# Cross-attention softmax stage: probability transposes split into two row halves packed over three PSUM banks, exponentials regrouped, and weighting matmuls moved later in the TensorE order

A Trainium2 kernel in raw Bass, reviewed for correctness before it was run.

## The reference

~~~python
import numpy as np
import jax
import jax.numpy as jnp
def _softmax(x, axis=-1):
    return jax.nn.softmax(x, axis=axis)
def _gelu(x):
    return jax.nn.gelu(x, approximate=True)
def _silu(x):
    return jax.nn.silu(x)
def _sigmoid(x):
    return jax.nn.sigmoid(x)
def _layernorm(x, axis=-1, eps=1e-05):
    m = jnp.mean(x, axis=axis, keepdims=True)
    v = jnp.var(x, axis=axis, keepdims=True)
    return (x - m) / jnp.sqrt(v + eps)
def _scatter_add(tgt, idx, src, axis=0):
    return tgt.at[idx].add(src)
def _segment_sum(src, seg, n):
    return jax.ops.segment_sum(src, seg, n)
kernel_name = 'mk_flamingo_gated_d1_seqx_r4_bd5774'
def setup_inputs(seed: int=0):
    np.random.seed(seed)
    _w = jnp.asarray
    def _rec_inputs():
        import jax
        import jax.numpy as jnp
        _rk = jax.random.key(seed)
        x = 0.0003765 + 1 * jax.random.normal(jax.random.fold_in(_rk, 1), (32, 112, 256), jnp.float32)
        _lenS = 112 - jax.random.randint(jax.random.fold_in(_rk, 7), (32,), 0, max(1, 112 // 4) + 1, jnp.int32)
        _lenS2 = 375 - jax.random.randint(jax.random.fold_in(_rk, 8), (32,), 0, max(1, 375 // 4) + 1, jnp.int32)
        _ctx_1024P = jax.random.normal(jax.random.fold_in(_rk, 11), (32, 16, 256), jnp.float32)
        _ctx_1024c = jax.random.dirichlet(jax.random.fold_in(_rk, 511), 0.3 * jnp.ones((16,), jnp.float32), (32, 375))
        _ctx_1024t = jnp.einsum('bsk,bkd->bsd', _ctx_1024c, _ctx_1024P)
        _ctx_1024t = _ctx_1024t * jax.lax.rsqrt(jnp.mean(jnp.square(_ctx_1024t)) + 1e-12) * 0.953939
        ctx_1024 = -0.000292821 + 1.00034 * (_ctx_1024t + 0.3 * jax.random.normal(jax.random.fold_in(_rk, 611), (32, 375, 256), jnp.float32))
        _validS = jnp.arange(112)[None, :] < _lenS[:, None]
        _validS2 = jnp.arange(375)[None, :] < _lenS2[:, None]
        _causal = jnp.tril(jnp.ones((112, 112), dtype=bool))
        mask_1x1xSxS2_fk1 = jnp.where(jnp.broadcast_to(_validS2[0:1, None, None, :], (1, 1, 112, 375)), 1.0, 0.0).astype(jnp.float32)
        _g = jax.random.normal(jax.random.fold_in(_rk, 9001), (2, 1), jnp.float32)
        _g = jnp.sign(_g) * jnp.maximum(jnp.abs(_g), 1.0) + (_g == 0) * 1.0
        g_xattn = _g[0]
        g_ffn = _g[1]
        return (x, ctx_1024, mask_1x1xSxS2_fk1, g_xattn, g_ffn)
    x, ctx_1024, mask_1x1xSxS2_fk1, g_xattn, g_ffn = _rec_inputs()
    def _L0_xattn_setup():
        import jax, jax.numpy as jnp
        import numpy as np
        B, S, E, H = (2, 512, 256, 16)
        D = E // H
        def _split_heads(x):
            b, s, _ = x.shape
            return x.reshape(b, s, H, D).transpose(0, 2, 1, 3)
        key = jax.random.key(seed)
        ks = jax.random.split(key, 12)
        scale = 1.0 / np.sqrt(E)
        inp = {'v': jax.random.normal(ks[0], (B, S, E), jnp.float32), 'k': jax.random.normal(ks[1], (B, S, E), jnp.float32), 'q': jax.random.normal(ks[2], (B, S, E), jnp.float32), 'mask': jnp.triu(jnp.ones((S, S), jnp.float32), k=1)[None, None, :, :], 'wq': jax.random.normal(ks[3], (E, E), jnp.float32) * scale, 'bq': jnp.zeros((E,), jnp.float32), 'wk': jax.random.normal(ks[4], (E, E), jnp.float32) * scale, 'bk': jnp.zeros((E,), jnp.float32), 'wv': jax.random.normal(ks[5], (E, E), jnp.float32) * scale, 'bv': jnp.zeros((E,), jnp.float32), 'wo': jax.random.normal(ks[6], (E, E), jnp.float32) * scale, 'bo': jnp.zeros((E,), jnp.float32)}
        return inp
    _L0_xattn_all = _L0_xattn_setup()
    _L0_xattn_in = {k: v for k, v in _L0_xattn_all.items() if k in ('wq', 'bq', 'wk', 'bk', 'wv', 'bv', 'wo', 'bo')}
    del _L0_xattn_all
    def _L0_ffn_setup():
        import jax, jax.numpy as jnp
        import numpy as np
        B, T, DIM = (2, 512, 256)
        H, DH, E, K = (16, 64, 8, 2)
        key = jax.random.key(seed)
        ks = jax.random.split(key, 7)
        s = 0.02
        return {'x': jax.random.normal(ks[0], (B, T, DIM), jnp.float32), 'Wq': jax.random.normal(ks[1], (H, DH, DIM), jnp.float32) * s, 'Wk': jax.random.normal(ks[2], (H, DH, DIM), jnp.float32) * s, 'Wv': jax.random.normal(ks[3], (E, DH, DIM), jnp.float32) * s, 'Ws': jax.random.normal(ks[4], (H, E, DIM), jnp.float32) * s, 'Wd': jax.random.normal(ks[5], (H, E, DIM), jnp.float32) * s, 'Wo': jax.random.normal(ks[6], (E, DIM, DH), jnp.float32) * s}
    _L0_ffn_all = _L0_ffn_setup()
    _L0_ffn_in = {k: v for k, v in _L0_ffn_all.items() if k in ('Wq', 'Wk', 'Wv', 'Ws', 'Wd', 'Wo')}
    del _L0_ffn_all
    return {'x': x, 'ctx_1024': ctx_1024, 'mask_1x1xSxS2_fk1': mask_1x1xSxS2_fk1, 'g_xattn': g_xattn, 'g_ffn': g_ffn, 'L0_xattn_wq': _L0_xattn_in['wq'], 'L0_xattn_bq': _L0_xattn_in['bq'], 'L0_xattn_wk': _L0_xattn_in['wk'], 'L0_xattn_bk': _L0_xattn_in['bk'], 'L0_xattn_wv': _L0_xattn_in['wv'], 'L0_xattn_bv': _L0_xattn_in['bv'], 'L0_xattn_wo': _L0_xattn_in['wo'], 'L0_xattn_bo': _L0_xattn_in['bo'], 'L0_ffn_Wq': _L0_ffn_in['Wq'], 'L0_ffn_Wk': _L0_ffn_in['Wk'], 'L0_ffn_Wv': _L0_ffn_in['Wv'], 'L0_ffn_Ws': _L0_ffn_in['Ws'], 'L0_ffn_Wd': _L0_ffn_in['Wd'], 'L0_ffn_Wo': _L0_ffn_in['Wo']}
def reference(x, ctx_1024, mask_1x1xSxS2_fk1, g_xattn, g_ffn, L0_xattn_wq, L0_xattn_bq, L0_xattn_wk, L0_xattn_bk, L0_xattn_wv, L0_xattn_bv, L0_xattn_wo, L0_xattn_bo, L0_ffn_Wq, L0_ffn_Wk, L0_ffn_Wv, L0_ffn_Ws, L0_ffn_Wd, L0_ffn_Wo):
    import jax
    import jax.numpy as jnp
    def _L0_xattn_ref(v, k, q, mask, wq, bq, wk, bk, wv, bv, wo, bo):
        import jax, jax.numpy as jnp
        import numpy as np
        B, S, E, H = (2, 512, 256, 16)
        D = E // H
        def _split_heads(x):
            b, s, _ = x.shape
            return x.reshape(b, s, H, D).transpose(0, 2, 1, 3)
        qh = _split_heads(q @ wq + bq)
        kh = _split_heads(k @ wk + bk)
        vh = _split_heads(v @ wv + bv)
        logits = jnp.einsum('bhqd,bhkd->bhqk', qh, kh) / jnp.sqrt(jnp.float32(D))
        logits = logits + mask * -1000000000.0
        attn = jax.nn.softmax(logits, axis=-1)
        out = jnp.einsum('bhqk,bhkd->bhqd', attn, vh)
        out = out.transpose(0, 2, 1, 3).reshape(q.shape[0], -1, E)
        return out @ wo + bo
    def _L0_ffn_ref(x, Wq, Wk, Wv, Ws, Wd, Wo):
        import jax, jax.numpy as jnp
        import numpy as np
        B, T, DIM = (2, 512, 256)
        H, DH, E, K = (16, 64, 8, 2)
        scale = DH ** (-0.5)
        q = jnp.einsum('btc,hdc->bhtd', x, Wq)
        k = jnp.einsum('btc,hdc->bhtd', x, Wk)
        gate_v = jnp.einsum('btc,hec->bthe', x, Ws)
        w, sel = jax.lax.top_k(gate_v, K)
        wsig = jax.nn.sigmoid(w)
        oh = jax.nn.one_hot(sel, E, dtype=x.dtype)
        mix_v = jnp.einsum('bthk,bthke->bthe', wsig, oh)
        proj_v = jnp.einsum('btc,edc->bted', x, Wv)
        v = jnp.einsum('bthe,bted->bhtd', mix_v, proj_v)
        scores = jnp.einsum('bhid,bhjd->bhij', q * scale, k)
        probs = jax.nn.softmax(scores, axis=-1)
        attn = jnp.einsum('bhij,bhjd->bihd', probs, v)
        gate_o = jnp.einsum('btc,hec->bthe', x, Wd)
        _, sel_o = jax.lax.top_k(gate_o, K)
        mask_o = jax.nn.one_hot(sel_o, E, dtype=x.dtype).sum(axis=3)
        res = jnp.einsum('bthe,bthd,efd->bthf', mask_o, attn, Wo)
        return res.sum(axis=2)
    x = x + jnp.tanh(g_xattn[0]) * _L0_xattn_ref(ctx_1024, ctx_1024, _layernorm(x, axis=-1), mask_1x1xSxS2_fk1, L0_xattn_wq, L0_xattn_bq, L0_xattn_wk, L0_xattn_bk, L0_xattn_wv, L0_xattn_bv, L0_xattn_wo, L0_xattn_bo)
    x = x + jnp.tanh(g_ffn[0]) * _L0_ffn_ref(_layernorm(x, axis=-1), L0_ffn_Wq, L0_ffn_Wk, L0_ffn_Wv, L0_ffn_Ws, L0_ffn_Wd, L0_ffn_Wo)
    return x
_drawn_inputs = setup_inputs
def setup_inputs(seed=0):
    import zlib
    import numpy as np
    out = dict(_drawn_inputs(seed))
    spreads = {'L0_xattn_bq': (0.0, 0.354),
     'L0_xattn_bk': (0.0, 0.8),
     'L0_xattn_bv': (0.0, 0.1),
     'L0_xattn_bo': (0.0, 0.1)}
    factors = {'L0_ffn_Wq': 8.0, 'L0_ffn_Wk': 8.0}
    for name, (base, spread) in spreads.items():
        noise = np.random.default_rng([zlib.crc32(name.encode()), seed]).standard_normal(out[name].shape)
        drawn = base * np.exp(spread * noise) if base else spread * noise
        out[name] = jnp.asarray(drawn.astype(out[name].dtype))
    for name, factor in factors.items():
        out[name] = (out[name] * factor).astype(out[name].dtype)
    return out
~~~

## The kernel before

This version passed the check below.

Parts that the change does not touch are left out, as marked.

~~~python
from contextlib import ExitStack
import concourse.bass as bass
from concourse import mybir
F32 = mybir.dt.float32
BF16 = mybir.dt.bfloat16
ALU = mybir.AluOpType
ACT = mybir.ActivationFunctionType
AXX = mybir.AxisListType.X
P = 128
PSUM_BANK = 512
LN_EPS = 1e-5
MASK_SCALE = -1e9
LEAST = -3.0e38
PARTS = 3
Q_COPIES = 5
STACKED = ((0, 3, 1), (3, 3, 2), (6, 2, 0))
def wait_all(eng, met, *waits):
    waits = [(sem, n if isinstance(n, int) else eng.to_reg(n)) for sem, n in waits]
    eng.wait_ge(met, 1)
    for sem, n in waits:
        eng.wait_ge(sem, n)
def load_ctx(sp, z, c, rows, p):
    full = (z.KC - 1) * P
    sp.dma_start(c.ctx_in[:, p, 0:z.KC - 1, :], rows[0:full].rearrange("(k p) e -> p k e", p=P)).then_inc(c.ctx_loaded[p], 16)
    sp.dma_start(c.ctx_in[0:z.KL, p, z.KC - 1, :], rows[full:z.S2]).then_inc(c.ctx_loaded[p], 16)
def flat(ap):
    return ap.rearrange("a s e -> (a s) e")
# ... lines 28 to 41 left out
def prepare(nc, z, d, c):
    B, S, E, EC = z.B, z.S, z.E, z.EC
    SMALL = 5
    with ExitStack() as ctx:
        sb = lambda name, shape: ctx.enter_context(nc.sbuf_tensor(name, shape, F32))
        sem = lambda name: ctx.enter_context(nc.semaphore(name))
# ... lines 48 to 50 left out
        psum_bias = ctx.enter_context(nc.psum_tensor("p_bias", [P, 2, EC], F32))
# ... lines 52 to 57 left out
        def _(sp):
# ... lines 59 to 66 left out
            sp.dma_start(c.bo[:, :], row(d.bo).to_broadcast([S, E])).then_inc(small_loaded, 16)
            sp.dma_start(c.bv[:, :], row(d.bv).to_broadcast([z.KP, E])).then_inc(small_loaded, 16)
            sp.dma_start(c.maskb[:, :], d.mask.rearrange("a b s k -> (a b s) k")).then_inc(small_loaded, 16)
            sp.wait_ge(c.ctx_cleared, 1)
# ... lines 71 to 80 left out
        def _(pool):
            pool.memset(c.ident[:, :], 0.0).then_inc(zeroed, 1)
            pool.memset(c.tok16[:, :], 1.0).then_inc(zeroed, 1)
            pool.memset(c.tok8[:, :], 1.0).then_inc(zeroed, 1)
            pool.wait_ge(zeroed, 3)
            pool.memset(c.ctx_in[:, :, z.KC - 1, :], 0.0).then_inc(c.ctx_cleared, 1)
            steps = 0
            def keep(t, compare, fill, base, pattern, mult):
# ... lines 89 to 92 left out
                pool.wait_ge(consts_ready, steps)
            keep(c.ident[:, :], ALU.not_equal, 1.0, 0, [[-1, P]], 1)
            for t, base, pattern, width in (
                (c.tok16[:, :], 0, [[-z.X, 16]], z.X),
# ... lines 97 to 101 left out
        def _(dve):
# ... lines 103 to 115 left out
            dve.tensor_copy(c.bk[:, :], psum_bias[:, 1, :]).then_inc(bias_done, 1)
        @block.tensor
        def _(pe):
            pe.wait_ge(consts_ready, 5)
            pe.wait_ge(permuted, 3)
            for n in range(2):
                for t in range(EC):
                    last = nc.tensor.transpose(psum_bias[:, n, t:t + 1], bias_row[:, n, t * P:(t + 1) * P], c.ident[0:1, 0:1])
            last.then_inc(bias_turned, 1)
def weight_turns(z, c):
# ... lines 126 to 131 left out
    turns.append((3, [c.wg_in[:, k, e * P:(e + 1) * P] for e in range(z.EC) for k in range(2)],
                  c.wgT[:, :, :].rearrange("p e n -> p (e n)")))
    for m in range(0, z.X // 2, 2):
        turns.append((3, [c.wo_in[:, f, 2 * (m + k):2 * (m + k) + 2, :].rearrange("p e d -> p (e d)")
                          for k in range(2) for f in range(z.EC)],
                      c.wo2T[:, m:m + 2, :].rearrange("p e f -> p (e f)")))
    return turns
def cross(nc, z, d, c):
    B, S, E, EC, H, G, KC, KP, S2, D = z.B, z.S, z.E, z.EC, z.H, z.G, z.KC, z.KP, z.S2, z.D
    NG = H // G
    STACK_LOADS = 16 * 2 * len(STACKED)
    VW = 32
    with ExitStack() as ctx:
        sb = lambda name, shape, dt=F32: ctx.enter_context(nc.sbuf_tensor(name, shape, dt))
        ps = lambda name, shape: ctx.enter_context(nc.psum_tensor(name, shape, F32))
        sem = lambda name: ctx.enter_context(nc.semaphore(name))
        ctx_in, ctx_loaded = c.ctx_in, c.ctx_loaded
        SK = KC * KP
        ctxT = sb("ctxT", [P, 2, EC, SK])
        k32, k_rest = sb("k32", [P, EC, S2]), sb("k_rest", [P, EC, S2])
        k_parts = sb("k_parts", [P, 2, PARTS, EC, S2], BF16)
        K_stack = sb("K_stack", [P, 2, H, S2], BF16)
        Q_stack = sb("Q_stack", [P, 2, H, S], BF16)
        V = sb("V", [KP, 2, KC, H, VW])
        raw = sb("raw", [S, 2, G, S2])
        neg_max = sb("neg_max", [S, 2, G])
        shifted = sb("shifted", [S, 2, G, SK])
        probsT = sb("probsT", [KP, 2, KC, G * S])
        headsT = sb("headsT", [P, NG * S])
        recip = sb("recip", [S, H])
        heads = sb("heads", [S, H, D])
        outT = sb("outT", [P, EC, S])
        minus_half = sb("minus_half", [S, 1])
        stats, moments = sb("stats", [S, 6]), sb("moments", [S, 2])
        var_eps, rstd = sb("var_eps", [S, 1]), sb("rstd", [S, 1])
        xn, xnT = sb("xn", [S, E]), sb("xnT", [P, EC, S])
        q32, q_rest = sb("q32", [P, EC, S]), sb("q_rest", [P, EC, S])
        q_parts = sb("q_parts", [P, PARTS, EC, S], BF16)
        bank_s = [ps(f"bank_s{i}", [P, PSUM_BANK]) for i in range(2)]
        bank_t = ps("bank_t", [P, KC, PSUM_BANK])
        bank_o = ps("bank_o", [P, PSUM_BANK])
        bank_ab = ps("bank_ab", [P, 2, PSUM_BANK])
# ... lines 174 to 180 left out
        half_set = sem("half_set")
        stats_done, moments_done, eps_added, rstd_done, xn_done, xbias_done = (
            sem(n) for n in ("stats_done", "moments_done", "eps_added", "rstd_done", "xn_done", "xbias_done"))
        xt_ready, xt_copied, q_ready, q_copied = sem("xt_ready"), sem("xt_copied"), sem("q_ready"), sem("q_copied")
        q_rest_done, q_second, q_split = sem("q_rest_done"), sem("q_second"), sem("q_split")
        q_stored = [sem(f"q_stored{i}") for i in range(2)]
        wt_ready, wt_copied = sem("wt_ready"), [sem(f"wt_copied{i}") for i in range(2)]
        turns, turn_banks = weight_turns(z, c), [bank_s[0], bank_s[1], bank_o]
        q_dram = nc.dram_tensor("q_dram", (B, Q_COPIES, E, S), BF16).ap()
        k_dram = nc.dram_tensor("k_dram", (B, PARTS, E, S2), BF16).ap()
        scores_ready, scores_read, shift_done = sem("scores_ready"), sem("scores_read"), sem("shift_done")
        turned, exp_done, pv_done = sem("turned"), sem("exp_done"), sem("pv_done")
        headsT_copied, heads_ready, recip_done, heads_done = sem("headsT_copied"), sem("heads_ready"), sem("recip_done"), sem("heads_done")
        outT_ready, outT_copied, y_ready, x_done = sem("outT_ready"), sem("outT_copied"), sem("y_ready"), sem("x_done")
        block = ctx.enter_context(nc.Block())
        def batches(eng, body):
            body(0, 0, 0, True, True, False)
            body(1, 1, 0, False, True, False)
            for b in range(2, B - 2):
                body(b, b % 2, b // 2, False, True, False)
            body(B - 2, 0, B // 2 - 1, False, False, False)
            body(B - 1, 1, B // 2 - 1, False, False, True)
        @block.sync
        def _(sp):
            def load(b, p):
                load_ctx(sp, z, c, flat(d.ctx[bass.ds(b, 1)]), p)
            def exchange(b, p, i):
# ... lines 208 to 212 left out
                sp.dma_start(by_partition(q_dram[bass.ds(b, 1), PARTS:Q_COPIES]), q_parts[:, 0:Q_COPIES - PARTS, :, :]).then_inc(q_stored[p], 16)
                if not (isinstance(b, int) and b < 2):
                    sp.wait_ge(scores_ready, H * (b - 1))
                sp.wait_ge(k_stored[p], 16 * i + 16)
# ... lines 217 to 223 left out
            def load_x(g):
                if g == 1:
                    sp.wait_ge(wt_ready, len(turns))
                first = g * z.GX
                sp.dma_start(c.X[0:S, first:first + z.GX, :], d.x[first:first + z.GX].rearrange("b s e -> s b e")).then_inc(c.x_loaded[g], 16)
# ... lines 229 to 250 left out
            for p in range(2):
                body(B - 4 + p, p, B // 2 - 2, False)
        @block.tensor
        def _(pe):
            def transposes(b, i, p):
                pe.wait_ge(ctx_loaded[p], 32 * i + 32)
                start = isinstance(b, int) and b < 2
                if not start:
                    pe.wait_ge(v_copied, 2 * (b - 1))
                if not (start and b == 0):
                    pe.wait_ge(q_copied, (EC + 1) * b)
                for e in range(EC):
                    for k in range(KC):
                        last = nc.tensor.transpose(bank_ab[:, e, k * KP:(k + 1) * KP],
                                                   ctx_in[:, p, k, e * P:(e + 1) * P], c.ident[0:KP, 0:KP])
                last.then_inc(ctxT_ready, 1)
            def keys(b, p, t):
                if t == 0:
                    pe.wait_ge(ctxT_copied, b + 1)
                for e in range(EC):
                    last = nc.tensor.matmul(bank_ab[:, t, 0:S2], c.wk[:, e, t * P:(t + 1) * P], ctxT[:, p, e, 0:S2],
                                            start=(e == 0), stop=(e == EC - 1))
                last.then_inc(k_ready, 1)
            def turn_x(b):
                pe.wait_ge(xn_done, b + 1)
                for e in range(EC):
                    last = nc.tensor.transpose(bank_ab[:, 0, e * S:(e + 1) * S], xn[:, e * P:(e + 1) * P], c.ident[0:S, 0:S])
                last.then_inc(xt_ready, 1)
            def queries(b):
                pe.wait_ge(xt_copied, b + 1)
                for t in range(EC):
                    for e in range(EC):
                        last = nc.tensor.matmul(bank_ab[:, 0, t * S:(t + 1) * S], c.wq[:, e, t * P:(t + 1) * P], xnT[:, e, :],
                                                start=(e == 0), stop=(e == EC - 1))
                last.then_inc(q_ready, 1)
            def values(p, k, start=False):
                dst = bank_t[0:KP, k, 0:E] if start else bank_ab[0:KP, k // 2, (k % 2) * E:(k % 2 + 1) * E]
                for e in range(EC):
                    last = nc.tensor.matmul(dst, ctxT[:, p, e, k * KP:(k + 1) * KP],
                                            c.wv[:, e, :], start=(e == 0), stop=(e == EC - 1))
                return last
            def scores(b, p, i, h, first):
                if h == 0:
                    pe.wait_ge(stack_loaded[p], STACK_LOADS * i + STACK_LOADS)
                if not (first and h < 2):
                    pe.wait_ge(scores_read, H * b + h - 1)
                nc.tensor.matmul(bank_s[h % 2][0:S, 0:S2], Q_stack[:, p, h, :], K_stack[:, p, h, :],
                                 start=True, stop=True).then_inc(scores_ready, 1)
            def turn(b, g, first):
                pe.wait_ge(shift_done, H * b + G * g + G)
                for k in range(KC):
                    if not (first and g == 0):
                        pe.wait_ge(exp_done, KC * (NG * b + g - 1) + k + 1)
                    for j in range(G):
                        last = nc.tensor.transpose(bank_t[0:KP, k, j * S:(j + 1) * S],
                                                   shifted[:, g % 2, j, k * KP:(k + 1) * KP], c.ident[0:S, 0:S])
                    last.then_inc(turned, 1)
            def weigh(b, p, g, first):
                if g == 0:
                    pe.wait_ge(v_copied, 2 * b + 2)
                    if first:
                        pe.wait_ge(v_set, 1)
                    else:
                        pe.wait_ge(headsT_copied, b)
                for k in range(KC):
                    pe.wait_ge(exp_done, KC * (NG * b + g) + k + 1)
                    for j in range(G):
                        last = nc.tensor.matmul(bank_o[j * VW:(j + 1) * VW, g * S:(g + 1) * S], V[:, p, k, G * g + j, :],
                                                probsT[:, g % 2, k, j * S:(j + 1) * S], start=(k == 0), stop=(k == KC - 1))
                last.then_inc(pv_done, 1)
            def heads_back(b):
                pe.wait_ge(headsT_copied, b + 1)
                for g in range(NG):
                    last = nc.tensor.transpose(bank_ab[0:S, 0, g * P:(g + 1) * P], headsT[:, g * S:(g + 1) * S], c.ident[:, :])
                last.then_inc(heads_ready, 1)
            def heads_turn(b):
                pe.wait_ge(heads_done, b + 1)
                flat_heads = heads[:, :, :].rearrange("s h d -> s (h d)")
                for e in range(EC):
                    last = nc.tensor.transpose(bank_ab[:, 1, e * S:(e + 1) * S], flat_heads[:, e * P:(e + 1) * P], c.ident[0:S, 0:S])
                last.then_inc(outT_ready, 1)
            def project(b):
                pe.wait_ge(outT_copied, b + 1)
                for e in range(EC):
                    last = nc.tensor.matmul(bank_ab[0:S, 1, 0:E], outT[:, e, :], c.wo[:, e, :], start=(e == 0), stop=(e == EC - 1))
                last.then_inc(y_ready, 1)
            def body(b, p, i, first, ahead, last):
                back, front = not first, not last
                S_ = lambda *hs: [scores(b, p, i, h, first) for h in hs]
                S_(0, 1)
                if back:
                    turn(b - 1, NG - 1, False)
                S_(2)
                if ahead:
                    transposes(b + 2, i + 1, p)
                S_(3)
                if back:
                    weigh(b - 1, 1 - p, NG - 1, False)
                S_(4)
                if ahead:
                    keys(b + 2, p, 0)
                S_(5)
                turn(b, 0, first)
                S_(6, 7)
                if ahead:
                    keys(b + 2, p, 1)
                weigh(b, p, 0, first)
                if back:
                    if ahead:
                        pe.wait_ge(k_copied, 2 * (EC * (b + 2) + 1))
                    heads_back(b - 1)
                S_(8)
                turn(b, 1, False)
                S_(9)
                if ahead:
                    pe.wait_ge(k_copied, 2 * EC * (b + 3))
                if back:
                    heads_turn(b - 1)
                S_(10)
                if front:
                    values(1 - p, 0)
                    values(1 - p, 1).then_inc(va_ready, 1)
                S_(11)
                weigh(b, p, 1, False)
                S_(12)
                if back:
                    project(b - 1)
                S_(13)
                turn(b, 2, False)
                if ahead:
                    pe.wait_ge(v_copied, 2 * b + 3)
                    turn_x(b + 2)
                S_(14, 15)
                if front:
                    if back:
                        pe.wait_ge(x_done, b)
                    values(1 - p, 2).then_inc(vb_ready, 1)
                if ahead:
                    queries(b + 2)
                weigh(b, p, 2, False)
            def turn_weights(*numbers):
                for n in numbers:
                    load, srcs, _ = turns[n]
                    if n == 0 or load != turns[n - 1][0]:
                        pe.wait_ge(c.weights_loaded[load], 16 * (4 if load == 3 else 1))
                    if n >= 3:
                        pe.wait_ge(wt_copied[(n - 3) % 2], (n - 3) // 2 + 1)
                    for k, src in enumerate(srcs):
                        last = nc.tensor.transpose(turn_banks[n % 3][:, k * P:(k + 1) * P], src, c.ident[:, :])
                    last.then_inc(wt_ready, 1)
            transposes(0, 0, 0)
            keys(0, 0, 0)
# ... lines 403 to 413 left out
            keys(1, 1, 0)
            keys(1, 1, 1)
            turn_weights(4, 5)
            pe.wait_ge(k_copied, 4 * EC)
            turn_x(1)
            turn_weights(6)
            queries(1)
            turn_weights(*range(7, len(turns)))
            for n in range(2):
                pe.wait_ge(wt_copied[n], (len(turns) + 1 - n) // 2)
            pe.wait_ge(v_copied, 2)
            batches(pe, body)
            turn(B - 1, NG - 1, False)
            weigh(B - 1, 1, NG - 1, False)
            heads_back(B - 1)
            heads_turn(B - 1)
            project(B - 1)
        @block.scalar
        def _(act):
            def ctx_copy(b, p, start):
                act.wait_ge(ctxT_ready, b + 1)
                if not start:
                    act.wait_ge(vb_ready, b - 1)
                act.activation(ctxT[:, p, :, :], bank_ab[:, :, 0:SK], ACT.Copy).then_inc(ctxT_copied, 1)
            def key_copy(b, p, i, t):
                act.wait_ge(k_ready, EC * b + t + 1)
                if t == 0 and not (isinstance(b, int) and b == 0):
                    act.wait_ge(k_split, b)
                    if not (isinstance(b, int) and b == 1):
                        act.wait_ge(k_stored[p], 16 * i)
                for dst in (k32[:, t, :], k_parts[:, p, 0, t, :]):
                    act.activation(dst, bank_ab[:, t, 0:S2], ACT.Identity, bias=c.bk[:, t:t + 1]).then_inc(k_copied, 1)
            def copy_x(b):
                act.wait_ge(xt_ready, b + 1)
                if not (isinstance(b, int) and b == 0):
                    act.wait_ge(q_ready, b)
                act.activation(xnT[:, :, :].rearrange("p e s -> p (e s)"), bank_ab[:, 0, 0:EC * S], ACT.Copy).then_inc(xt_copied, 1)
            def query_copy(b, p, i):
                act.wait_ge(q_ready, b + 1)
                if not (isinstance(b, int) and b == 0):
                    act.wait_ge(q_split, b)
                    act.wait_ge(q_stored[1 - p], 32 * (i + p))
                for t in range(EC):
                    act.activation(q32[:, t, :], bank_ab[:, 0, t * S:(t + 1) * S], ACT.Identity,
                                   bias=c.bq[:, t:t + 1], scale=float(D) ** -0.5).then_inc(q_copied, 1)
                act.wait_ge(q_copied, (EC + 1) * b + EC)
                act.activation(q_parts[:, 0, :, :], q32[:, :, :], ACT.Copy).then_inc(q_copied, 1)
            def key_second(b, p):
                act.wait_ge(k_rest_done, b + 1)
                act.activation(k_parts[:, p, 1, :, :], k_rest[:, :, :], ACT.Copy).then_inc(k_second, 1)
            def exps(b, g, first):
                if not (first and g < 2):
                    act.wait_ge(pv_done, NG * b + g - 1)
                for k in range(KC):
                    act.wait_ge(turned, KC * (NG * b + g) + k + 1)
                    act.activation(probsT[:, g % 2, k, :], bank_t[0:KP, k, 0:G * S], ACT.Exp).then_inc(exp_done, 1)
            def heads_copy(b, first):
                act.wait_ge(pv_done, NG * b + NG)
                if not first:
                    act.wait_ge(heads_ready, b)
                act.activation(headsT[:, :], bank_o[:, 0:NG * S], ACT.Copy).then_inc(headsT_copied, 1)
            def out_copy(b, first):
                act.wait_ge(outT_ready, b + 1)
                if not first:
                    act.wait_ge(y_ready, b)
                act.activation(outT[:, :, :].rearrange("p e s -> p (e s)"), bank_ab[:, 1, 0:EC * S], ACT.Copy).then_inc(outT_copied, 1)
            def body(b, p, i, first, ahead, last):
                second = isinstance(b, int) and b == 1
                if not first:
                    exps(b - 1, NG - 1, False)
                if ahead:
                    ctx_copy(b + 2, p, False)
                if not first:
                    heads_copy(b - 1, second)
                if ahead:
                    key_copy(b + 2, p, i + 1, 0)
                exps(b, 0, first)
                if ahead:
                    key_copy(b + 2, p, i + 1, 1)
                exps(b, 1, first)
                if not first:
                    out_copy(b - 1, second)
                if ahead:
                    key_second(b + 2, p)
                exps(b, 2, False)
                if ahead:
                    copy_x(b + 2)
                    query_copy(b + 2, p, i + 1)
# ... lines 502 to 505 left out
            for b in range(2):
# ... lines 507 to 509 left out
                for t in range(EC):
                    key_copy(b, b, 0, t)
                if b == 1:
                    copy_weights(4)
# ... lines 514 to 518 left out
                if b == 0:
                    copy_weights(0)
            copy_weights(*range(8, len(turns), 2))
            batches(act, body)
            exps(B - 1, NG - 1, False)
            heads_copy(B - 1, False)
            out_copy(B - 1, False)
        @block.vector
        def _(dve):
            def value_copy(b, p, half, start=False):
                dve.wait_ge(va_ready if half == 0 else vb_ready, b + 1)
                for k in ((0, 1) if half == 0 else (2,)):
                    src = bank_t[0:KP, k, 0:E] if start else bank_ab[0:KP, k // 2, (k % 2) * E:(k % 2 + 1) * E]
                    last = dve.tensor_tensor(V[:, p, k, :, 0:D], src.rearrange("p (h d) -> p h d", d=D),
                                             c.bv[:, :].rearrange("p (h d) -> p h d", d=D), ALU.add)
                last.then_inc(v_copied, 1)
            def score_max(b, first, *heads):
                for h in heads:
                    g, j = h // G, h % G
                    free = [] if first and h < 2 * G else [(shift_done, H * b + h - 2 * G + 1)]
                    wait_all(dve, v_set, (scores_ready, H * b + h + 1), *free)
                    dve.tensor_tensor_reduce(raw[:, g % 2, j, :], bank_s[h % 2][0:S, 0:S2], c.maskb[:, :], -1.0, -LEAST,
                                             ALU.add, ALU.min, neg_max[:, g % 2, j:j + 1]).then_inc(scores_read, 1)
            def normalise(b, first):
                sums = bank_ab[0:S, 0, :].rearrange("s (h w) -> s h w", w=VW)
                dve.wait_ge(heads_ready, b + 1)
                if not first:
                    dve.wait_ge(heads_done, b)
                dve.reciprocal(recip[:, :].unsqueeze(2), sums[:, :, D:D + 1]).then_inc(recip_done, 1)
                dve.wait_ge(recip_done, b + 1)
                if not first:
                    dve.wait_ge(outT_ready, b)
                dve.tensor_tensor(heads[:, :, :], sums[:, :, 0:D], recip[:, :].unsqueeze(2).to_broadcast([S, H, D]), ALU.mult).then_inc(heads_done, 1)
# ... lines 552 to 567 left out
            def split_queries(b):
                dve.wait_ge(q_copied, (EC + 1) * (b + 1))
                if not (isinstance(b, int) and b == 0):
                    dve.wait_ge(q_split, b)
                dve.tensor_tensor(q_rest[:, :, :], q32[:, :, :], q_parts[:, 0, :, :], ALU.subtract).then_inc(q_rest_done, 1)
# ... lines 573 to 576 left out
            def residual(b):
# ... lines 578 to 580 left out
                dve.scalar_tensor_tensor(xb, bank_ab[0:S, 1, 0:E], c.tanh_g[:, 0:1], xb, ALU.mult, ALU.add).then_inc(x_done, 1)
            def body(b, p, i, first, ahead, last):
                second = isinstance(b, int) and b == 1
                if ahead:
                    moments_of(b + 2)
                score_max(b, first, 0, 1)
                if not first and not last:
                    split_queries(b + 1)
                score_max(b, first, *range(2, 7))
                if ahead:
                    normalise_x(b + 2)
                score_max(b, first, 7)
                if not first:
                    normalise(b - 1, second)
                score_max(b, first, 8, 9, 10)
                if not last:
                    value_copy(b + 1, 1 - p, 0)
                score_max(b, first, 11, 12)
                if ahead:
                    key_third(b + 2, p)
                if not first:
                    residual(b - 1)
                score_max(b, first, 13, 14, 15)
                if not last:
                    value_copy(b + 1, 1 - p, 1)
            def copy_weights(*numbers):
# ... lines 607 to 619 left out
            copy_weights(3, 5)
            key_third(1, 1)
            split_queries(1)
            copy_weights(*range(7, len(turns), 2))
            batches(dve, body)
            normalise(B - 1, False)
            residual(B - 1)
        @block.gpsimd
        def _(pool):
            def shift(b, g, first):
                for j in range(G):
                    h = G * g + j
                    free = [] if j or (first and g < 2) else [(turned, KC * (NG * b + g - 1))]
                    wait_all(pool, v_set, (scores_read, H * b + h + 1), *free)
                    pool.tensor_scalar(shifted[:, g % 2, j, 0:S2], raw[:, g % 2, j, :], -1.0, neg_max[:, g % 2, j:j + 1],
                                       ALU.mult, ALU.add).then_inc(shift_done, 1)
            def key_rest(b, p):
                pool.wait_ge(k_copied, 2 * EC * (b + 1))
                if not (isinstance(b, int) and b == 0):
                    pool.wait_ge(k_split, b)
                pool.tensor_tensor(k_rest[:, :, :], k32[:, :, :], k_parts[:, p, 0, :, :], ALU.subtract).then_inc(k_rest_done, 1)
            def inverse_deviation(b):
                wait_all(pool, half_set, (moments_done, b + 1))
                pool.tensor_scalar(var_eps[:, :], moments[:, 1:2], LN_EPS, None, ALU.add).then_inc(eps_added, 1)
                pool.wait_ge(eps_added, b + 1)
                pool.tensor_tensor(rstd[:, :], var_eps[:, :], minus_half[:, :], ALU.pow).then_inc(rstd_done, 1)
            def add_bias(b):
                pool.wait_ge(xn_done, b + 1)
                xb = c.X[0:S, bass.ds(b, 1), :].rearrange("s a e -> s (a e)")
                pool.tensor_tensor(xb, xb, c.bo[:, :], ALU.add).then_inc(xbias_done, 1)
            def body(b, p, i, first, ahead, last):
                shift(b, 0, first)
                if ahead:
                    inverse_deviation(b + 2)
                shift(b, 1, first)
                if ahead:
                    key_rest(b + 2, p)
                shift(b, 2, first)
                if ahead:
                    add_bias(b + 2)
                shift(b, 3, first)
            pool.memset(shifted[:, :, :, S2:SK], LEAST)
            pool.memset(minus_half[:, :], -0.5).then_inc(half_set, 1)
            pool.memset(V[:, :, :, :, :], 0.0).then_inc(v_cleared, 1)
            pool.wait_ge(half_set, 1)
            for b in range(2):
                inverse_deviation(b)
                if b == 0:
                    pool.wait_ge(v_cleared, 1)
                    for p in range(2):
                        for k in range(KC):
                            last_set = pool.memset(V[:, p, k, :, D:D + 1], 1.0)
                    last_set.then_inc(v_set, 1)
# ... lines 673 to 675 left out
def switch(nc, z, d, c):
    B, S, E, EC, G, H, D, X, M2 = z.B, z.S, z.E, z.EC, z.G, z.H2, z.D2, z.X, z.M2
    NG = H // G
    T16, T8 = S // 16, S // 8
    W = D + 1
    PW, AW = D + H, W + X
    TOP_STEPS, TOP_FIRST, TOP_BEST = 13, 6, 7
    with ExitStack() as ctx:
        sb = lambda name, shape, dt=F32: ctx.enter_context(nc.sbuf_tensor(name, shape, dt))
        ps = lambda name, shape: ctx.enter_context(nc.psum_tensor(name, shape, F32))
        sem = lambda name: ctx.enter_context(nc.semaphore(name))
        pair_sem = lambda name: [sem(f"{name}{p}") for p in range(2)]
        dram = lambda name, shape: nc.dram_tensor(name, shape, F32).ap()
# ... lines 689 to 745 left out
        HALVES = ((0, D), (D, S))
# ... lines 747 to 814 left out
        def _(pe):
# ... lines 816 to 869 left out
            def scores(b, half):
                Q, h = pair_of(b)
                pe.wait_ge(q_copied, 4 * Q + 2 + 2 * half)
                pe.wait_ge(kk_copied, 4 * Q + 2 + 2 * half)
                wait(pe, shift_done, NG * b + 2 * half)
                for j in range(G):
                    m = G * half + j
# ... lines 877 to 881 left out
            def turn(b, half):
                pe.wait_ge(shift_done, NG * b + 2 * half + 2)
                wait(pe, exp_done, 2 * (2 * b + half))
                wait(pe, att_copied, 2 * (2 * b + half))
                for m in range(2 * G):
                    g, j = member(half, m)
                    for n, (lo, hi) in enumerate(HALVES):
                        last = nc.tensor.transpose(bank_t[0:S, n, m * (hi - lo):(m + 1) * (hi - lo)], shifted[lo:hi, g % 2, j, :], c.ident[lo:hi, lo:hi])
                last.then_inc(turned, 1)
            def weigh(b, half):
                p, i = b % 2, b // 2
                if half == 0:
                    pe.wait_ge(v_loaded[p], 16 * i + 16)
                pe.wait_ge(mv_copied, 2 * min(b + 2, B))
                wait(pe, att_copied, 2 * (2 * b + half))
                pe.wait_ge(exp_done, 2 * (2 * b + half) + 2)
                for m in range(2 * G):
                    for lo, hi in HALVES:
# ... lines 900 to 982 left out
        def _(act):
# ... lines 984 to 992 left out
            def negated_exp(b):
                act.wait_ge(top_step, TOP_STEPS * b + TOP_BEST)
                act.activation(sig[:, :, :], best[:, :, 0:H], ACT.Exp, scale=-1.0).then_inc(negexp_done, 1)
            def copy_proj(b):
                act.wait_ge(proj_ready, b + 1)
                wait(act, pm_stored[b % 2], 16 * (b // 2))
                act.activation(pm[:, b % 2, :, 0:D], bank_ab[0:S, 1, 0:X * D].rearrange("s (e d) -> s e d", d=D), ACT.Copy).then_inc(proj_copied, 1)
            def copy_queries(pair, f):
                Q, h = pair
                if f == 0:
                    wait(act, scores_ready, NG * 2 * (Q - 1))
                act.wait_ge(q_ready, 4 * Q + f + 1)
                act.activation(qT[:, h, 2 * f:2 * f + 2, :, :].rearrange("p m r s -> p (m r s)"),
                               bank_ab[:, 0, 0:4 * S], ACT.Copy, scale=float(D) ** -0.5).then_inc(q_copied, 1)
            def copy_keys(pair, f):
                Q, h = pair
                act.wait_ge(kk_ready, 4 * Q + f + 1)
                if f == 0:
                    wait(act, scores_ready, NG * 2 * (Q - 1))
                act.activation(kT[:, h, 2 * f:2 * f + 2, :, :].rearrange("p m r s -> p (m r s)"),
                               bank_ab[:, 0, 0:4 * S], ACT.Copy).then_inc(kk_copied, 1)
# ... lines 1014 to 1021 left out
            def exps(b, half):
                act.wait_ge(turned, 2 * b + half + 1)
                wait(act, pv_done, 2 * b + half - 1)
                for n, (lo, hi) in enumerate(HALVES):
                    act.activation(probsT[:, half, :, lo:hi], bank_t[0:S, n, 0:2 * G * (hi - lo)].rearrange("s (m q) -> s m q", m=2 * G),
                                   ACT.Exp).then_inc(exp_done, 1)
            def copy_attention(b, half):
                act.wait_ge(pv_done, 2 * b + half + 1)
# ... lines 1030 to 1074 left out
        def _(dve):
# ... lines 1076 to 1121 left out
            def shift(b, g):
                dve.wait_ge(scores_ready, NG * b + g + 1)
                sc = bank_s[g % 2][0:S, 0:G * S].rearrange("s (j t) -> s j t", j=G)
                dve.tensor_reduce(neg_max[:, g % 2, :], sc, AXX, ALU.max).then_inc(max_done, 1)
                dve.wait_ge(max_done, NG * b + g + 1)
                wait(dve, turned, 2 * b + g // 2)
                dve.tensor_tensor(shifted[:, g % 2, :, :], sc, neg_max[:, g % 2, :].unsqueeze(2).to_broadcast([S, G, S]), ALU.subtract).then_inc(shift_done, 1)
            def invert_sums(b):
                p, i = b % 2, b // 2
# ... lines 1131 to 1233 left out
def flamingo_kernel(nc, ins, out):
# ... lines 1235 to 1239 left out
    with ExitStack() as ctx:
        sb = lambda name, shape: ctx.enter_context(nc.sbuf_tensor(name, shape, F32))
# ... lines 1242 to 1250 left out
        with ExitStack() as inner:
            sb1 = lambda name, shape: inner.enter_context(nc.sbuf_tensor(name, shape, F32))
            c.ctx_in = sb1("ctx_in", [z.KP, 2, z.KC, z.E])
            c.ctx_loaded = [inner.enter_context(nc.semaphore(f"ctx_loaded{i}")) for i in range(2)]
            c.ctx_cleared = inner.enter_context(nc.semaphore("ctx_cleared"))
            c.x_loaded = [inner.enter_context(nc.semaphore(f"x_loaded{i}")) for i in range(z.B // z.GX)]
            c.vo_loaded = inner.enter_context(nc.semaphore("vo_loaded"))
# ... lines 1258 to 1269 left out
            c.weights_loaded = [inner.enter_context(nc.semaphore(f"weights_loaded{i}")) for i in range(4)]
# ... lines 1271 to 1273 left out
_INS = ['x', 'ctx_1024', 'mask_1x1xSxS2_fk1', 'g_xattn', 'g_ffn', 'L0_xattn_wq', 'L0_xattn_bq', 'L0_xattn_wk',
        'L0_xattn_bk', 'L0_xattn_wv', 'L0_xattn_bv', 'L0_xattn_wo', 'L0_xattn_bo', 'L0_ffn_Wq', 'L0_ffn_Wk',
        'L0_ffn_Wv', 'L0_ffn_Ws', 'L0_ffn_Wd', 'L0_ffn_Wo']
def kernel(**inputs):
# ... lines 1278 to 1283 left out
    for name in _INS:
        a = _np.ascontiguousarray(inputs[name])
        arrays[f"in_{name}_dram"] = a
        args.append(nc.dram_tensor(f"in_{name}_dram", a.shape, _mybir.dt.from_np(a.dtype), kind="ExternalInput").ap())
    out = nc.dram_tensor("out_0_dram", inputs["x"].shape, _mybir.dt.float32, kind="ExternalOutput").ap()
# ... lines 1289 to 1292 left out
~~~

## The change

The transpose of the shifted scores is split into query rows 0–63 and 64–111, so that two row tiles of the TensorE array can work side by side. The 24 pieces per head group are packed by `PLACES` into the three banks of `bank_t`. ScalarE then takes four exponentials per group, each writing its piece of `probsT`, now laid out by unit `G * k + j`. The weighting matmuls, and `heads_copy` on ScalarE, move later so that neither engine waits for the other's fresh result.

~~~diff
--- before.py
+++ after.py
@@ -140,8 +140,11 @@
     B, S, E, EC, H, G, KC, KP, S2, D = z.B, z.S, z.E, z.EC, z.H, z.G, z.KC, z.KP, z.S2, z.D
     NG = H // G
     STACK_LOADS = 16 * 2 * len(STACKED)
     VW = 32
+    UNITS, LOW = KC * G, z.S - 48
+    PLACES = ((0, 8, 0, 0, 0), (0, 10, 1, 1, 0), (8, 12, 0, 2, 0), (10, 12, 1, 2, 4 * LOW))
+    HALVES = ((0, LOW), (LOW, z.S))
     with ExitStack() as ctx:
         sb = lambda name, shape, dt=F32: ctx.enter_context(nc.sbuf_tensor(name, shape, dt))
         ps = lambda name, shape: ctx.enter_context(nc.psum_tensor(name, shape, F32))
         sem = lambda name: ctx.enter_context(nc.semaphore(name))
@@ -155,9 +158,9 @@
         V = sb("V", [KP, 2, KC, H, VW])
         raw = sb("raw", [S, 2, G, S2])
         neg_max = sb("neg_max", [S, 2, G])
         shifted = sb("shifted", [S, 2, G, SK])
-        probsT = sb("probsT", [KP, 2, KC, G * S])
+        probsT = sb("probsT", [KP, 2, UNITS, S])
         headsT = sb("headsT", [P, NG * S])
         recip = sb("recip", [S, H])
         heads = sb("heads", [S, H, D])
         outT = sb("outT", [P, EC, S])
@@ -189,8 +192,9 @@
         q_dram = nc.dram_tensor("q_dram", (B, Q_COPIES, E, S), BF16).ap()
         k_dram = nc.dram_tensor("k_dram", (B, PARTS, E, S2), BF16).ap()
         scores_ready, scores_read, shift_done = sem("scores_ready"), sem("scores_read"), sem("shift_done")
         turned, exp_done, pv_done = sem("turned"), sem("exp_done"), sem("pv_done")
+        upper_done = sem("upper_done")
         headsT_copied, heads_ready, recip_done, heads_done = sem("headsT_copied"), sem("heads_ready"), sem("recip_done"), sem("heads_done")
         outT_ready, outT_copied, y_ready, x_done = sem("outT_ready"), sem("outT_copied"), sem("y_ready"), sem("x_done")
         block = ctx.enter_context(nc.Block())
         def batches(eng, body):
@@ -297,27 +301,36 @@
                 nc.tensor.matmul(bank_s[h % 2][0:S, 0:S2], Q_stack[:, p, h, :], K_stack[:, p, h, :],
                                  start=True, stop=True).then_inc(scores_ready, 1)
             def turn(b, g, first):
                 pe.wait_ge(shift_done, H * b + G * g + G)
-                for k in range(KC):
-                    if not (first and g == 0):
-                        pe.wait_ge(exp_done, KC * (NG * b + g - 1) + k + 1)
-                    for j in range(G):
-                        last = nc.tensor.transpose(bank_t[0:KP, k, j * S:(j + 1) * S],
-                                                   shifted[:, g % 2, j, k * KP:(k + 1) * KP], c.ident[0:S, 0:S])
-                    last.then_inc(turned, 1)
+                if not (first and g == 0):
+                    pe.wait_ge(exp_done, len(PLACES) * (NG * b + g))
+                def one(half, u):
+                    lo, hi = HALVES[half]
+                    (bank, column), = [(bank, column + (u - first_u) * (hi - lo)) for first_u, end, h, bank, column in PLACES
+                                       if h == half and first_u <= u < end]
+                    k, j = u // G, u % G
+                    return nc.tensor.transpose(bank_t[0:KP, bank, column:column + hi - lo], shifted[lo:hi, g % 2, j, k * KP:(k + 1) * KP], c.ident[lo:hi, lo:hi])
+                for u in range(UNITS):
+                    if u == 8:
+                        pe.wait_ge(upper_done, NG * b + g + 1)
+                    one(0, u)
+                    last = one(1, (u + UNITS - 2) % UNITS)
+                    if u == 1:
+                        last.then_inc(upper_done, 1)
+                last.then_inc(turned, 1)
             def weigh(b, p, g, first):
                 if g == 0:
                     pe.wait_ge(v_copied, 2 * b + 2)
                     if first:
                         pe.wait_ge(v_set, 1)
                     else:
                         pe.wait_ge(headsT_copied, b)
+                pe.wait_ge(exp_done, len(PLACES) * (NG * b + g + 1))
                 for k in range(KC):
-                    pe.wait_ge(exp_done, KC * (NG * b + g) + k + 1)
                     for j in range(G):
                         last = nc.tensor.matmul(bank_o[j * VW:(j + 1) * VW, g * S:(g + 1) * S], V[:, p, k, G * g + j, :],
-                                                probsT[:, g % 2, k, j * S:(j + 1) * S], start=(k == 0), stop=(k == KC - 1))
+                                                probsT[:, g % 2, G * k + j, :], start=(k == 0), stop=(k == KC - 1))
                 last.then_inc(pv_done, 1)
             def heads_back(b):
                 pe.wait_ge(headsT_copied, b + 1)
                 for g in range(NG):
@@ -338,29 +351,29 @@
                 back, front = not first, not last
                 S_ = lambda *hs: [scores(b, p, i, h, first) for h in hs]
                 S_(0, 1)
                 if back:
+                    weigh(b - 1, 1 - p, NG - 2, False)
                     turn(b - 1, NG - 1, False)
                 S_(2)
                 if ahead:
                     transposes(b + 2, i + 1, p)
-                S_(3)
+                S_(3, 4)
+                if ahead:
+                    keys(b + 2, p, 0)
+                S_(5)
                 if back:
                     weigh(b - 1, 1 - p, NG - 1, False)
-                S_(4)
-                if ahead:
-                    keys(b + 2, p, 0)
-                S_(5)
                 turn(b, 0, first)
                 S_(6, 7)
                 if ahead:
                     keys(b + 2, p, 1)
-                weigh(b, p, 0, first)
                 if back:
                     if ahead:
                         pe.wait_ge(k_copied, 2 * (EC * (b + 2) + 1))
                     heads_back(b - 1)
                 S_(8)
+                weigh(b, p, 0, first)
                 turn(b, 1, False)
                 S_(9)
                 if ahead:
                     pe.wait_ge(k_copied, 2 * EC * (b + 3))
@@ -369,14 +382,13 @@
                 S_(10)
                 if front:
                     values(1 - p, 0)
                     values(1 - p, 1).then_inc(va_ready, 1)
-                S_(11)
-                weigh(b, p, 1, False)
-                S_(12)
+                S_(11, 12)
                 if back:
                     project(b - 1)
                 S_(13)
+                weigh(b, p, 1, False)
                 turn(b, 2, False)
                 if ahead:
                     pe.wait_ge(v_copied, 2 * b + 3)
                     turn_x(b + 2)
@@ -386,9 +398,8 @@
                         pe.wait_ge(x_done, b)
                     values(1 - p, 2).then_inc(vb_ready, 1)
                 if ahead:
                     queries(b + 2)
-                weigh(b, p, 2, False)
             def turn_weights(*numbers):
                 for n in numbers:
                     load, srcs, _ = turns[n]
                     if n == 0 or load != turns[n - 1][0]:
@@ -422,8 +433,9 @@
             for n in range(2):
                 pe.wait_ge(wt_copied[n], (len(turns) + 1 - n) // 2)
             pe.wait_ge(v_copied, 2)
             batches(pe, body)
+            weigh(B - 1, 1, NG - 2, False)
             turn(B - 1, NG - 1, False)
             weigh(B - 1, 1, NG - 1, False)
             heads_back(B - 1)
             heads_turn(B - 1)
@@ -463,11 +475,13 @@
                 act.activation(k_parts[:, p, 1, :, :], k_rest[:, :, :], ACT.Copy).then_inc(k_second, 1)
             def exps(b, g, first):
                 if not (first and g < 2):
                     act.wait_ge(pv_done, NG * b + g - 1)
-                for k in range(KC):
-                    act.wait_ge(turned, KC * (NG * b + g) + k + 1)
-                    act.activation(probsT[:, g % 2, k, :], bank_t[0:KP, k, 0:G * S], ACT.Exp).then_inc(exp_done, 1)
+                act.wait_ge(turned, NG * b + g + 1)
+                for first_u, end, half, bank, column in PLACES:
+                    lo, hi = HALVES[half]
+                    act.activation(probsT[:, g % 2, first_u:end, lo:hi], bank_t[0:KP, bank, column:column + (end - first_u) * (hi - lo)].rearrange("p (u q) -> p u q", q=hi - lo),
+                                   ACT.Exp).then_inc(exp_done, 1)
             def heads_copy(b, first):
                 act.wait_ge(pv_done, NG * b + NG)
                 if not first:
                     act.wait_ge(heads_ready, b)
@@ -482,12 +496,12 @@
                 if not first:
                     exps(b - 1, NG - 1, False)
                 if ahead:
                     ctx_copy(b + 2, p, False)
+                if ahead:
+                    key_copy(b + 2, p, i + 1, 0)
                 if not first:
                     heads_copy(b - 1, second)
-                if ahead:
-                    key_copy(b + 2, p, i + 1, 0)
                 exps(b, 0, first)
                 if ahead:
                     key_copy(b + 2, p, i + 1, 1)
                 exps(b, 1, first)
@@ -628,9 +642,9 @@
         def _(pool):
             def shift(b, g, first):
                 for j in range(G):
                     h = G * g + j
-                    free = [] if j or (first and g < 2) else [(turned, KC * (NG * b + g - 1))]
+                    free = [] if j or (first and g < 2) else [(turned, NG * b + g - 1)]
                     wait_all(pool, v_set, (scores_read, H * b + h + 1), *free)
                     pool.tensor_scalar(shifted[:, g % 2, j, 0:S2], raw[:, g % 2, j, :], -1.0, neg_max[:, g % 2, j:j + 1],
                                        ALU.mult, ALU.add).then_inc(shift_done, 1)
             def key_rest(b, p):
~~~

## The check

The check is the build for the chip, then a run in the instruction-level simulator with its race detector on. The run must end, and the outputs must be finite and agree with the reference within bounds. The ways it can end:

A. it passes
B. a data race: two accesses to the same memory (SBUF, PSUM or DRAM) that nothing orders, a PSUM bank conflict among them
C. a semaphore race: a wait that different increments can meet, or an increment or clear that is not ordered with a wait and can change what the wait sees
D. deadlock or hang: instructions wait on each other for ever, whether the build finds the cycle, the simulator stops, or the run times out
E. NaN or inf turns up in an output or on the way
F. wrong values: finite, but they differ from the reference by more than the check allows
G. a read of memory that was never written or still holds another tile's data, or an access out of bounds
H. the build refuses the kernel: no space, an operand or instruction that the hardware rules do not allow, or a check of the builder such as low-precision accumulation
I. the chip stops the program with an error

## The review, before the run

Sizes used: S=112, G=4, NG=4, KC=3, KP=128, so UNITS=12, LOW=64 and the halves are 64 and 48 wide.

**Layout of `bank_t`.**
- The four places fill bank 0 columns 0–511, bank 1 columns 0–479, bank 2 columns 0–255 and bank 2 columns 256–351. None crosses a bank and none overlaps.
- Every (half, u) matches exactly one place, so the one-element unpacking holds.
- `k, j = u // G, u % G` on the writing side agrees with `probsT[:, g % 2, G * k + j, :]` in `weigh`.
- `exps` input and output shapes agree: [128, n, hi-lo].
- `probsT` keeps its byte size.

**Row tiles sharing a bank.** This is the new danger. The Trainium skill (PSUM — Partial Sum Buffer) says that writes from different row tiles into one bank and quadrant collide.
- Lower half: bank 0 for u=0–7, then bank 2 for u=8–11.
- Upper half, rotated by ten: units 10 and 11 in bank 2 at u=0 and 1, then bank 1.
- Only bank 2 is shared. `pe.wait_ge(upper_done, NG * b + g + 1)` before u=8 waits for the increment on the second upper piece. There is one increment per turn, and turns run in order 4b+g.
- Across turns, `exp_done >= 4(4b+g)` follows `turned`, so the previous turn has finished entirely.

**Completion of a turn.** `turned` sits on the last upper piece, and a lower piece precedes it. The Trainium skill (TensorE: Matmul & The Clock Gate) says matmuls complete in program order. `switch` already uses the same two-half scheme with a single increment.

**Counts, with n = 4b+g.**
- `shift` reuses `shifted[g % 2]` after `turned >= n-1`, which means turn n-2 is done.
- `exps` waits for `turned >= n+1` and `pv_done >= n-1`, so weigh n-2 has released `probsT`.
- `weigh` waits for `exp_done >= 4(n+1)`.
- The weigh order stays 0, 1, 2, 3 for each batch. The moved group 2 uses `1 - p`, and the tail adds `weigh(B - 1, 1, NG - 2, False)`, so none is missing or doubled.

**Deadlock.**
- ScalarE's `exps(b-1,3)` needs weigh(b-1,1) and turn(b-1,3). Both precede PE's wait for its result.
- `key_copy(b+2,0)` now precedes `heads_copy(b-1)`. PE likewise runs `keys(b+2,0)` before weigh(b-1,3).
- `exps(b,0)` needs weigh(b-1,2), which is issued after S1.
- `exps(b,1)` needs weigh(b-1,3) and turn(b,1). `out_copy` follows it, and `project` comes after S12.
- `exps(b,2)` needs weigh(b,0) and turn(b,2), both before `queries`.
- DVE's `normalise(b-1)` needs `heads_back`, which needs only score heads up to 5 read. No cycle was found.

**`bank_o` and V.** weigh(b,0) still waits for `headsT_copied >= b`. Weigh 2 and 3 of batch b-1 precede `values` for b+1, whose `va_ready` releases that half of V.

**Least trusted place.** `heads_back(b-1)` now comes before weigh(b,0), so it loses the `v_copied >= 2b+2` wait ahead of its bank 0 write.
- With `ahead`, `transposes(b+2)` waits for `v_copied >= 2(b+1)`.
- At b=30, bank 0 last held queries(31). `query_copy(31)` precedes `heads_copy(29)` on ScalarE, and `headsT_copied` is awaited.
- At b=31, bank 0 holds values(31, 0–1). DVE runs `value_copy(31, ·, 0)` after score head 10 of batch 30. PE's S0 waits for `scores_read >= 495`, which is head 14 and later on the same engine.
- Completion in DVE order is already relied on inside `value_copy`, where only the last instruction increments.
- Bank 1 is still guarded: weigh(b,0) precedes `heads_turn`.

**Other points.** The padding columns 375–383 keep their LEAST fill. `ident[64:112, 64:112]` is the matching identity block. PSUM still takes 8 banks, and one semaphore is added. Exponential inputs are unchanged, so the numerics match the earlier version.

Chances: A 0.87, B 0.06, C 0.01, D 0.02, E 0.005, F 0.015, G 0.005, H 0.01, I 0.005.

Forecast: A

## The result

The version passed the check. It also gave the right result on a Trainium2 chip.

## An earlier try

An earlier version of this change failed with a data race:

~~~text
PsumBankConflict: PSUM bank conflict (core 0): PE WRITE(bank_t) and the earlier PE WRITE(bank_t) both use PSUM bank 4, partitions 0-31, and nothing orders them: the earlier instruction is PE instruction #112 and engine PE is only synchronized with PE instructions through #104. PSUM collision: two Tensor Engine matmuls from different row tiles (stationary operands at SBUF partitions 64 and 0, tiling mode 64x128) write the same PSUM bank quadrant (partitions 0-127 and 0-127) without ordering. The PE array runs different row tiles of one tiling mode concurrently; on trn2 this is NRT error 1004 (PSUM_COLLISION) at 4 or more fp32 columns per matmul and silently wrong sums at 1-2 columns. Order the two with a semaphore wait, or put them on different banks. (neuron-cc's scheduler fences such pairs, in a pass concourse does not run; Tile serializes the accesses to each PSUM bank.)
Prior Instruction I-832 :  PE Matmult out=[dt.float32@bank_t_set+1328:[[1536, 128], [1, 48]]] in=[dt.float32@ident_set+8256:[[128, 48], [1, 48]], dt.float32@shifted_set+198016:[[3072, 48], [1, 128]]] start_tensor_calc=True stop_tensor_calc=True is_transpose=True tile_size=(64, 128) tile_position=(64, 0) 
[cut]
~~~

From that version to this one:

~~~diff
--- before.py
+++ after.py
@@ -187,18 +187,19 @@
         xt_ready, xt_copied, q_ready, q_copied = sem("xt_ready"), sem("xt_copied"), sem("q_ready"), sem("q_copied")
         q_rest_done, q_second, q_split = sem("q_rest_done"), sem("q_second"), sem("q_split")
         q_stored = [sem(f"q_stored{i}") for i in range(2)]
         wt_ready, wt_copied = sem("wt_ready"), [sem(f"wt_copied{i}") for i in range(2)]
         turns, turn_banks = weight_turns(z, c), [bank_s[0], bank_s[1], bank_o]
         q_dram = nc.dram_tensor("q_dram", (B, Q_COPIES, E, S), BF16).ap()
         k_dram = nc.dram_tensor("k_dram", (B, PARTS, E, S2), BF16).ap()
         scores_ready, scores_read, shift_done = sem("scores_ready"), sem("scores_read"), sem("shift_done")
         turned, exp_done, pv_done = sem("turned"), sem("exp_done"), sem("pv_done")
+        upper_done = sem("upper_done")
         headsT_copied, heads_ready, recip_done, heads_done = sem("headsT_copied"), sem("heads_ready"), sem("recip_done"), sem("heads_done")
         outT_ready, outT_copied, y_ready, x_done = sem("outT_ready"), sem("outT_copied"), sem("y_ready"), sem("x_done")
         block = ctx.enter_context(nc.Block())
         def batches(eng, body):
             body(0, 0, 0, True, True, False)
             body(1, 1, 0, False, True, False)
             for b in range(2, B - 2):
                 body(b, b % 2, b // 2, False, True, False)
             body(B - 2, 0, B // 2 - 1, False, False, False)
@@ -304,20 +305,24 @@
                 if not (first and g == 0):
                     pe.wait_ge(exp_done, len(PLACES) * (NG * b + g))
                 def one(half, u):
                     lo, hi = HALVES[half]
                     (bank, column), = [(bank, column + (u - first_u) * (hi - lo)) for first_u, end, h, bank, column in PLACES
                                        if h == half and first_u <= u < end]
                     k, j = u // G, u % G
                     return nc.tensor.transpose(bank_t[0:KP, bank, column:column + hi - lo], shifted[lo:hi, g % 2, j, k * KP:(k + 1) * KP], c.ident[lo:hi, lo:hi])
                 for u in range(UNITS):
+                    if u == 8:
+                        pe.wait_ge(upper_done, NG * b + g + 1)
                     one(0, u)
                     last = one(1, (u + UNITS - 2) % UNITS)
+                    if u == 1:
+                        last.then_inc(upper_done, 1)
                 last.then_inc(turned, 1)
             def weigh(b, p, g, first):
                 if g == 0:
                     pe.wait_ge(v_copied, 2 * b + 2)
                     if first:
                         pe.wait_ge(v_set, 1)
                     else:
                         pe.wait_ge(headsT_copied, b)
                 pe.wait_ge(exp_done, len(PLACES) * (NG * b + g + 1))
~~~

## Which parts matter

Each of these was run through the same check:

- the change without its part at lines 193 to 319 (from `headsT_copied, heads_ready, recip_done, heads_done = sem("headsT_copie`) of the kernel before: was refused by the build ("IndexError: slice (Some(112), Some(224), None) for dimension 3 is out of range [0, 112] for [128, 2, 12, 112] /   line 426, in _: batches(pe, body) /   line 200, in batches: body(0, 0, 0, True, True, False)")
- the change without its part at lines 467 to 632 (from `for k in range(KC):`) of the kernel before: was refused by the build ("AssertionError: activation free size mismatch: AP[0] has 112 elements per partition, AP[1] has 448 elements per partition /   line 534, in _: batches(act, body) /   line 201, in batches: body(0, 0, 0, True, True, False)")

## Why

**The bank shared by two row tiles.** `PLACES` puts lower-half pieces in banks 0 and 2 and upper-half pieces in banks 2 and 1. Only bank 2 of `bank_t` receives writes from both row tiles.

The earlier try shows that this sharing is a real hazard. The tool reported two writes to `bank_t` "from different row tiles" with nothing ordering them. Its prior instruction writes `bank_t_set+1328`, which is 2·512 + 304, so bank 2, column 304. By `PLACES` that is 256 + (11 − 10)·48, the upper piece of unit 11. The shifted offset agrees: 64 rows of 3072 elements, then j = 3 and k = 2.

The loop issues that piece at u = 1, since (1 + 10) % 12 = 11. The later instruction is cut from the printout, but in the code the first lower piece in bank 2 is u = 8. The rotation `(u + UNITS - 2) % UNITS` was already there and put twelve pieces between the two. Distance in the instruction stream did not count as order.

The passing version adds `last.then_inc(upper_done, 1)` at u = 1 and `pe.wait_ge(upper_done, NG * b + g + 1)` at u = 8. There is one increment per turn. Turns run with n = 4b + g rising by one, as 4b−1, 4b, 4b+1, 4b+2 in each body (the first body has no earlier turn to finish, and the tail runs the last one), so the count matches on every trip. Incrementing at u = 0 would leave unit 11 uncovered, and waiting at u = 9 would leave lower unit 8 uncovered (neither run).

**From one turn to the next.** The next turn's first upper pieces go to bank 2, where the previous turn's last lower pieces went. They are ordered by `pe.wait_ge(exp_done, len(PLACES) * (NG * b + g))`. All four exponentials of the previous group must be done, and those followed `turned`.

**Buffers reused by parity.**
- `shifted[g % 2]` is rewritten after `turned >= n − 1`, when turn n − 2 is over.
- `probsT[:, g % 2]` is rewritten after `pv_done >= n − 1`, when weigh n − 2 is over.
- Keeping the old factor `KC` in the wait on `turned`, now one increment per group, would ask for counts that never come in time (not run).

**Layout.** Producer and consumer of `probsT` changed together. With the TensorE part left out, the build stopped at "slice (Some(112), Some(224), None) for dimension 3 is out of range". With the ScalarE part and the GpSimd wait on `turned` left out, it stopped at "activation free size mismatch", 112 against 448. Both were refused by the build, so they say nothing about ordering.

**The moved weighting.** `weigh(b - 1, 1 - p, NG - 2, False)` in the next body and `weigh(B - 1, 1, NG - 2, False)` in the tail keep every group weighed once and in order. Each `exps` after the first two groups waits for a weigh that the TensorE order issues before the turn depending on those exponentials, so these waits form no cycle.

**`heads_back` without the weigh wait.** `heads_back(b - 1)` now precedes `weigh(b, p, 0, first)` and loses its `v_copied` wait.
- While `ahead` holds, `transposes(b + 2)` waits for `v_copied >= 2(b + 1)`.
- At b = 30, bank 0 of `bank_ab` last held the queries of batch 31. `query_copy` reads them before `heads_copy(29)` on ScalarE, whose increment is awaited.
- At b = 31, the first score waits for `scores_read >= 495`, the increment of head 14 of batch 30. VectorE issues it after `value_copy(31, …, 0)`.

**Not settled.** No run isolates the moved weigh calls, the swap of `key_copy` and `heads_copy`, or the new place of `heads_back`. The full version passed with the race detector on; these arguments rest on reading the code.

## On a chip

A simulator pass leaves open whether the row tiles really keep apart on silicon: the Trainium skill (PSUM — Partial Sum Buffer) reports error 1004 for such collisions at four or more fp32 columns and silently wrong sums at one or two, and the pieces here are 64 and 48 columns wide. The reported chip run gave the right result, which supports the ordering, though a single result does not show how much timing margin any of the waits has.

## The review in hindsight

The forecast was right. The deciding step was "Only bank 2 is shared", followed by tying `pe.wait_ge(upper_done, NG * b + g + 1)` to "the increment on the second upper piece". That is exactly the pair of lines whose absence made the earlier try fail, on one of the two pieces the review named, unit 11 in bank 2. The review did not accept the rotation as enough; it looked for a semaphore.

It also chose a sensible second suspect, the lost `v_copied` wait before `heads_back`, and closed it with counts at b = 30 and b = 31. No run isolates that place, so the evidence agrees with the review there but does not test it by itself.

## What to carry to other kernels

When a full-height transpose or matmul is split into row tiles, list for each PSUM bank and partition quadrant which row tiles write it; where two do, look for a semaphore wait between them, even on one engine. Issuing the pieces far apart is not order: the earlier try had twelve pieces between the last upper and the first lower write of a turn in that bank and was still reported as a bank conflict. Put the increment on the last piece of the first tile in that bank and the wait before the first piece of the other, and check the count on every turn. In a loop, also find the wait that orders the second tile's last piece before the first tile's next piece in that bank; here it is the wait on `exp_done`.
